# Attention with layer norms, residual, top-k expert gating and feed-forward

A Trainium2 kernel in raw Bass, and a series of changes to it. Each change is traced through the code, then its result is given.

The kernel runs five phases; every change below lies in `combine`, which walks 64 chunks of 1024 pixels with two buffers each for `sum_v`, `sum_r`, `x`, `att`, `x1` and `tn`, chosen by `u`. There the sync queue loads the attention sums and `x`, the GpSimd engine adds the sums into `att[u]`, and the tensor engine projects them into the four banks of `y_ps`. The vector engine's `residual` adds `x[u]` to `y_ps` and writes `x1[u]`, and the layer norm writes `tn[u]`, which the tensor engine transposes for the gate logits. The scalar engine squares and takes roots, stores `x1[u]`, copies the transposes to `tnt` and keeps the logits. Every handover is a semaphore count, several with an initial count that stands for buffers that are free at the start.

## The inputs

The reference program's inputs, by name, type and shape:

~~~text
x: float32 [4, 256, 128, 128]
L0_conv_wq: float32 [256, 256]
L0_conv_wk: float32 [256, 256]
L0_conv_wv: float32 [256, 256]
L0_conv_wo: float32 [256, 256]
L0_conv_rq: float32 [16, 16, 128, 128]
L0_conv_rk: float32 [16, 16, 128, 128]
L0_conv_rv: float32 [16, 16, 128, 128]
L0_conv_Gq: float32 [16, 1, 1, 1]
L0_conv_Gk: float32 [16, 1, 1, 1]
L0_conv_Gv1: float32 [16, 1, 1, 1]
L0_conv_Gv2: float32 [16, 1, 1, 1]
L0_ffn_gate_w: float32 [64, 128]
L0_ffn_gate_b: float32 [64]
L0_ffn_weight1: float32 [64, 129, 512]
L0_ffn_weight2: float32 [64, 513, 128]
~~~

## The kernel

This version passes the check below. Parts that the changes do not touch are left out, as marked.

~~~python
from contextlib import ExitStack
import concourse.bass as bass
from concourse import mybir
P = 128
ALU = mybir.AluOpType
ACT = mybir.ActivationFunctionType
BF16 = mybir.dt.bfloat16
F32 = mybir.dt.float32
U32 = mybir.dt.uint32
AX_X = mybir.AxisListType.X
N, C, H, W = 4, 256, 128, 128
NH = 16
HD = C // NH
PIX = H * W
CHALF = C // P
EXPERTS, TOPK, HID = 64, 8, 512
CONV_EPS, TOKEN_EPS = 1e-6, 1e-5
ROOT = float(C) ** -0.25
BANK = 512
LARGEST = 3.4e38
class Scope:
    def __init__(self, nc, ctx, phase):
        self.nc, self.ctx, self.phase = nc, ctx, phase
    def sb(self, name, shape, dt=F32):
        return self.ctx.enter_context(self.nc.sbuf_tensor(f"{self.phase}_{name}", shape, dt))
    def ps(self, name, shape, dt=F32):
        return self.ctx.enter_context(self.nc.psum_tensor(f"{self.phase}_{name}", shape, dt))
    def sem(self, name):
        return self.ctx.enter_context(self.nc.semaphore(f"{self.phase}_{name}"))
# ... lines 30 to 34 left out
def prepare(nc, d):
    with ExitStack() as ctx:
# ... lines 37 to 55 left out
        def _(sp):
            for m, name in enumerate(("wq", "wk", "wv", "wo")):
                sp.dma_start(w_in[:, m], d[name].rearrange("(a o) c -> o a c", a=CHALF)).then_inc(w_loaded, 16)
            for a in range(CHALF):
                for g in range(P // HD):
                    sp.dma_start(gain_v[g * HD:(g + 1) * HD, a:a + 1],
                                 d["Gv1"][a * (NH // CHALF) + g].rearrange("a b c -> a (b c)").to_broadcast([HD, 1])).then_inc(gains_loaded, 16)
            sp.dma_start(gain_rv[:, :], d["Gv2"].rearrange("h b c e -> (b c e) h").to_broadcast([P, HD])).then_inc(gains_loaded, 16)
            for t, name in enumerate(("Gq", "Gk")):
                sp.dma_start(gain_r[:, t:t + 1], d[name].rearrange("h b c e -> h (b c e)")).then_inc(gains_loaded, 16)
            with sp.Fori(0, NH // 2) as i:
                for u in range(2):
                    sp.wait_ge(rv_turned, 4 * (2 * i + u) + 4)
                    for j in (0, W // 2):
                        sp.dma_start(rv_in[u][j:j + W // 2, :, :], d["rv"][:, bass.ds(2 * i + u, 1), j:j + W // 2].rearrange("c h j w -> (h j) c w")).then_inc(rv_loaded[u], 16)
            sp.wait_ge(w_scaled, CHALF + 3)
            for t in range(2):
                sp.dma_start(d["gain_t"][t], gain_r[:, t:t + 1]).then_inc(stored_w, 16)
            sp.wait_ge(w_copied, 8)
            for m in range(4):
                sp.dma_start(d["w_t"][m].rearrange("(a c) o -> c a o", a=CHALF), w_t[:, m]).then_inc(stored_w, 16)
            sp.wait_ge(stored_w, 96)
        @block.scalar
        def _(act):
            with act.Fori(0, NH // 2) as i:
                for u in range(2):
                    act.wait_ge(rv_copied, 4 * (2 * i + u) + 8)
                    act.dma_start(d["rv_t"][bass.ds(2 * i + u, 1)].rearrange("h w x -> (h w) x"),
                                  rv_out[u][:, :, :].rearrange("w j c -> w (j c)")).then_inc(rv_stored[u], 16)
            for u in range(2):
                act.wait_ge(rv_stored[u], 16 * (NH // 2 + 1))
        @block.vector
        def _(dve):
# ... lines 89 to 93 left out
            for a in range(CHALF):
                dve.tensor_scalar(w_in[:, 2, a], w_in[:, 2, a], gain_v[:, a:a + 1], None, ALU.mult).then_inc(w_scaled, 1)
            for m in range(2):
                dve.tensor_scalar(w_in[:, m], w_in[:, m], ROOT, None, ALU.mult).then_inc(w_scaled, 1)
            dve.tensor_scalar(gain_r[:, :], gain_r[:, :], ROOT, None, ALU.mult).then_inc(w_scaled, 1)
            for b in range(8):
                m, a = b // 2, b % 2
# ... lines 101 to 113 left out
        def _(pool):
            make_identity(pool, ident, ident_zero, ident_ready)
        @block.tensor
        def _(pe):
            pe.sem_inc(rv_turned, 8)
            pe.wait_ge(ident_ready, 1)
            pe.wait_ge(w_scaled, CHALF + 2)
            for b in range(8):
                m, a = b // 2, b % 2
                if b >= 4:
                    pe.wait_ge(w_copied, b - 3)
                for o in range(CHALF):
                    last = pe.transpose(w_ps[:, b % 4, o * P:(o + 1) * P], w_in[:, m, o, a * P:(a + 1) * P], ident[:, :])
                last.then_inc(w_turned, 1)
            with pe.Fori(0, NH // 2) as i:
                for u in range(2):
                    pe.wait_ge(rv_loaded[u], 32 * i + 32)
                    for b in range(4):
                        pe.wait_ge(rv_copied, 4 * (2 * i + u) + b + 1)
                        for c in range(4):
                            last = pe.transpose(rv_ps[:, b, c * P:(c + 1) * P], rv_in[u][:, 4 * b + c, :], ident[:, :])
                        last.then_inc(rv_turned, 1)
ROWS = 8
CHUNK = ROWS * W
NCHUNK = N * PIX // CHUNK
GROUPS = CHALF * ROWS
G = 4
PAIR = 2
class LayerNorm:
    TICKS = 8
    def __init__(self, s, eps):
# ... lines 145 to 148 left out
        self.tick, self.squared, self.rooted = s.sem("ln_tick"), s.sem("ln_squared"), s.sem("ln_rooted")
    def mean_of(self, dve, x, k):
        tick, base = self.tick, self.TICKS * k
        dve.tensor_reduce(self.t[:, :], x, AX_X, ALU.add).then_inc(tick, 1)
        dve.wait_ge(tick, base + 1)
        dve.tensor_scalar(self.mean[:, :], self.t[:, :], -1.0 / W, None, ALU.mult).then_inc(tick, 1)
    def centre(self, dve, x, k):
        tick, base = self.tick, self.TICKS * k
        dve.wait_ge(tick, base + 2)
        return dve.tensor_tensor(self.xc[:, :, :], x, self.mean[:, :].unsqueeze(2).broadcast_to([P, GROUPS, W]), ALU.add)
    def square(self, act, centred, count):
        act.wait_ge(centred, count)
        act.activation(self.sq[:, :, :], self.xc[:, :, :], ACT.Square).then_inc(self.squared, 1)
    def variance(self, dve, k):
        tick, base = self.tick, self.TICKS * k
        dve.wait_ge(self.squared, k + 1)
        dve.tensor_reduce(self.t[:, :], self.sq[:, :, :], AX_X, ALU.add).then_inc(tick, 1)
        dve.wait_ge(tick, base + 3)
        dve.tensor_scalar(self.var[:, :], self.t[:, :], 1.0 / W, self.eps, ALU.mult, ALU.add).then_inc(tick, 1)
    def root(self, act, k):
        act.wait_ge(self.tick, self.TICKS * k + 4)
        act.activation(self.std[:, :], self.var[:, :], ACT.Sqrt).then_inc(self.rooted, 1)
    def scale(self, dve, out, k):
        tick, base = self.tick, self.TICKS * k
        dve.wait_ge(self.rooted, k + 1)
        dve.reciprocal(self.inv[:, :], self.std[:, :]).then_inc(tick, 1)
        dve.wait_ge(tick, base + 5)
        dve.tensor_tensor(self.t[:, :], self.inv[:, :], self.inv[:, :], ALU.mult).then_inc(tick, 1)
        dve.wait_ge(tick, base + 6)
        dve.scalar_tensor_tensor(out=self.t[:, :], in0=self.t[:, :], scalar=-0.5, in1=self.var[:, :], op0=ALU.mult, op1=ALU.mult).then_inc(tick, 1)
        dve.wait_ge(tick, base + 7)
        dve.scalar_tensor_tensor(out=self.inv[:, :], in0=self.t[:, :], scalar=1.5, in1=self.inv[:, :], op0=ALU.add, op1=ALU.mult).then_inc(tick, 1)
        dve.wait_ge(tick, base + 8)
        return dve.tensor_tensor(out, self.xc[:, :, :], self.inv[:, :].unsqueeze(2).broadcast_to([P, GROUPS, W]), ALU.mult)
# ... lines 183 to 190 left out
def project(nc, d):
    with ExitStack() as ctx:
        s = Scope(nc, ctx, "proj")
        TILES = 8
# ... lines 195 to 213 left out
        def _(sp):
            for m in range(2):
                for a in range(CHALF):
                    sp.dma_start(w_qk[:, a, :, m, :], d["w_t"][m, a * P:(a + 1) * P, :].rearrange("c (h e) -> c h e", h=NH)).then_inc(w_loaded, 16)
            sp.dma_start(w_v[:, :, :], d["w_t"][2].rearrange("(a c) o -> c a o", a=CHALF)).then_inc(w_loaded, 16)
            sp.sem_inc(centred, 2)
            with sp.Fori(0, N) as n:
                with sp.Fori(0, H // ROWS // 2) as i:
                    for u in range(2):
                        k = n * (H // ROWS) + i * 2 + u
                        sp.wait_ge(centred, k + 1)
                        for a in range(CHALF):
                            sp.dma_start(x[u][:, a * ROWS:(a + 1) * ROWS, :].rearrange("c i w -> c (i w)"),
                                         x_in[bass.ds(n, 1), :, a, bass.ds((i * 2 + u) * CHUNK, CHUNK)].rearrange("n c x -> (n c) x")).then_inc(x_loaded[u], 16)
        @block.vector
        def _(dve):
            dve.sem_inc(v_done, 8)
            def body(k, u, first, last):
                def normalise(m, v):
                    dve.wait_ge(x_loaded[v], 16 * m + 32 - 16 * v)
                    ln.mean_of(dve, x[v][:, :, :], m)
                    ln.centre(dve, x[v][:, :, :], m).then_inc(centred, 1)
                    ln.variance(dve, m)
                    dve.wait_ge(v_done, 4 * m + 4)
                    ln.scale(dve, xn[v][:, :, :].rearrange("c a (i w) -> c (a i) w", w=W), m).then_inc(xn_ready, 1)
                if first:
                    normalise(0, 0)
                if not last:
                    normalise(k + 1, 1 - u)
            pipelined(dve, NCHUNK, body)
# ... lines 244 to 290 left out
        def _(pe):
            pe.wait_ge(w_loaded, 80)
            with pe.Fori(0, NCHUNK // 2) as i:
                for u in range(2):
                    k = 2 * i + u
                    pe.wait_ge(xn_ready, k + 1)
                    for sub in range(2):
                        for j in range(4):
                            pe.wait_ge(qk_read, TILES * k + 4 * sub + j + 1)
                            for a in range(CHALF):
                                last = pe.matmul(qk_ps[:, j], w_qk[:, a, 4 * j:4 * j + 4].rearrange("c h t e -> c (h t e)"), xn[u][:, a, sub * BANK:(sub + 1) * BANK],
                                                 start=a == 0, stop=a == CHALF - 1)
                            last.then_inc(qk_done, 1)
                        for b in (2 * sub, 2 * sub + 1):
                            pe.wait_ge(v_read, 4 * k + b + 1)
                            for r in range(2):
                                row = 2 * b + r
                                for a in range(CHALF):
                                    last = pe.matmul(v_ps[:, b, r * C:(r + 1) * C], xn[u][:, a, row * W:(row + 1) * W], w_v[:, a, :],
                                                     start=a == 0, stop=a == CHALF - 1)
                            last.then_inc(v_done, 1)
IU = 64
HU = H // IU
UPH = N * HU
UNITS = NH * UPH
BUFS = 4
JG = W // G
JB = BANK // IU
ROUNDS = 2 * JG // JB
PR = 8
PIECES = IU // PR
HR = PR // 2
HALVES = IU // HR
FILLS = IU // 16
HROWS = IU // 2
JT = JG // 2
STORES_G = JG // JT
STORES_R = W // JT
QUARTERS = JG // JB
TURN = 6 * BUFS
def attend(nc, d):
    with ExitStack() as ctx:
# ... lines 333 to 358 left out
        def row_of(p, r):
            return HROWS * (p // (PIECES // 2)) + ROWS * (2 * (p % 2) + r // HR) + HR * (p % (PIECES // 2) // 2) + r % HR
# ... lines 361 to 421 left out
            def before(h, k, ago):
                return (h, k - ago) if k >= ago else (h - 1, k - ago + UPH)
# ... lines 424 to 497 left out
        def _(pe):
# ... lines 499 to 558 left out
            def unit(u, v, parts):
                back2, back1, now, ahead1, ahead2 = parts
                for p in range(PIECES):
                    if p < 6:
                        scores_of(u, p, now, u + 1, v + 1, p + 2, ahead1)
                    else:
                        scores_of(u, p, now, u + 2, v + 2, p - 6, ahead2)
                    if p < 4 and back2:
                        sums_with_v(u - 2, v - 2, 2 + p // 2, p % 2)
                        sums_with_r(u - 2, v - 2, 2 + p // 2, p % 2)
                    if p >= 4 and back1:
                        sums_with_v(u - 1, v - 1, p // 2 - 2, p % 2)
                        sums_with_r(u - 1, v - 1, p // 2 - 2, p % 2)
# ... lines 572 to 578 left out
        def _(act):
# ... lines 580 to 587 left out
            def exp_half(u, v, p):
                act.wait_ge(added, HALVES * u + p + 1)
                for r in range(HR):
                    i = row_of(p // 2, p % 2 * HR + r)
                    last = act.activation(scores[v % BUFS][:, i, :], scores[v % BUFS][:, i, :], ACT.Exp, bias=negmax[v % BUFS][:, i:i + 1], scale=-1.0)
                last.then_inc(exped, 1)
            def read_r(u, b):
# ... lines 595 to 598 left out
            def unit(u, v, parts):
                back2, back1, now, ahead1, ahead2 = parts
                for p in range(PIECES):
                    for half in range(2):
                        if p == 0 and back1:
                            exp_half(u - 1, v - 1, HALVES - 2 + half)
                        if p and now:
                            exp_half(u, v, 2 * p - 2 + half)
                        if half == 0 and p % 2 == 0 and p < 6 and back2:
                            read_r(u - 2, 1 + p // 2)
                        if half == 0 and p == 6 and back1:
                            read_r(u - 1, 0)
                    if p < 6 and ahead1:
                        read_relative(u + 1, v + 1, p + 2)
                    if p >= 6 and ahead2:
                        read_relative(u + 2, v + 2, p - 6)
            for t in range(ROUNDS):
# ... lines 616 to 620 left out
        def _(dve):
            def sums_of(u, v, k):
                dve.wait_ge(exped, HALVES * u + 2 * k + 2)
                dve.tensor_reduce(piece(total[v], k), piece(scores[v], k), AX_X, ALU.add).then_inc(summed, 1)
                dve.wait_ge(summed, PIECES * u + k + 1)
                dve.reciprocal(piece(inverse[v], k), piece(total[v], k)).then_inc(inverted, 1)
            def read_v(u, b):
                dve.wait_ge(v_done, FILLS * u + b + 1)
                if b % 2 == 0:
                    later(dve, v_stored[b // 2], 64 * u)
                dve.tensor_copy(att_v[b // 2][:, b % 2].rearrange("p r w -> p (r w)"), ps[:, 6, :]).then_inc(v_read, 1)
            def add_and_largest(u, v, p):
                dve.wait_ge(own_done, PIECES * u + p + 1)
                if p == 0:
                    dve.wait_ge(rel_read, ROUNDS * u + ROUNDS)
                dve.sem_inc(begun, 1)
                for r in range(PR):
                    i = row_of(p, r)
                    last = dve.tensor_tensor_reduce(out=scores[v][:, i, :], in0=ps[:, 2 * (p % 2) + r // HR, (r % HR) * W:(r % HR + 1) * W], in1=scores[v][:, i, :],
                                                    scale=-1.0, scalar=LARGEST, op0=ALU.add, op1=ALU.min, accum_out=negmax[v][:, i:i + 1])
                    if r % HR == HR - 1:
                        last.then_inc(added, 1)
            BEHIND = 2
            def unit(u, v, parts):
                back2, back1, now, ahead1, ahead2 = parts
                for p in range(PIECES):
                    if now:
                        add_and_largest(u, v, p)
                    if p % 2 == 1 and p < 4 and back2:
                        read_v(u - 2, 2 + p // 2)
                    if p % 2 == 1 and p >= 4 and back1:
                        read_v(u - 1, p // 2 - 2)
                    k = p - BEHIND
                    if k >= 0 and now:
                        sums_of(u, v, k)
                    elif k < 0 and back1:
                        sums_of(u - 1, (v - 1) % BUFS, PIECES + k)
            for half in range(2):
                dve.memset(own[half][:, :, :, :, :], 0.0).then_inc(cleared, 1)
            dve.memset(ps[:, 6:8, :], 0.0).then_inc(cleared, 1)
            units(dve, unit)
        @block.gpsimd
        def _(pool):
            def scale_relative(h, a):
                part = slice(a * JB, (a + 1) * JB)
                pool.wait_ge(rs_loaded[a], 128 * h + 128)
                pool.wait_ge(gain_loaded, 128 * h + 128)
                pool.tensor_tensor(rs[:, part, :], rs[:, part, :], gain[:, :].unsqueeze(2).broadcast_to([P, JB, W]), ALU.mult).then_inc(rs_ready[a], 1)
            def normalise(u, v, p):
                pool.wait_ge(inverted, PIECES * u + p + 1)
                pool.tensor_tensor(piece(scores[v], p), piece(scores[v], p), piece(inverse[v], p).unsqueeze(3).broadcast_to([P, 2, HR, W]),
                                   ALU.mult).then_inc(normed, 1)
            def head(h, last):
                for k in range(UPH):
                    for p in range(PIECES):
                        if k == UPH - 2 and not last and p % 2 == 1:
                            scale_relative(h + 1, p // 2)
                        normalise(UPH * h + k, k % BUFS, p)
            for a in range(QUARTERS):
                scale_relative(0, a)
            with pool.Fori(0, NH - 1) as h:
                head(h, False)
            head(NH - 1, True)
def combine(nc, d):
    with ExitStack() as ctx:
        s = Scope(nc, ctx, "comb")
        PER = H // ROWS
        sum_v = [s.sb(f"sum_v{u}", [P, CHALF, CHUNK]) for u in range(2)]
        sum_r = [s.sb(f"sum_r{u}", [P, CHALF, STORES_R, ROWS, JT]) for u in range(2)]
        x = [s.sb(f"x{u}", [P, CHALF, CHUNK]) for u in range(2)]
        att = [s.sb(f"att{u}", [P, CHALF, CHUNK]) for u in range(2)]
        x1 = [s.sb(f"x1{u}", [P, CHALF, CHUNK]) for u in range(2)]
        tn = [s.sb(f"tn{u}", [P, GROUPS, W]) for u in range(2)]
        tnt = s.sb("tnt", [P, 4, BANK])
        logits = s.sb("logits", [P, P, H])
        wo = s.sb("wo", [P, CHALF, C])
        gate = s.sb("gate", [EXPERTS, W])
        gate_t = s.sb("gate_t", [P, EXPERTS])
        gate_b = s.sb("gate_b", [P, 1])
        ident = s.sb("ident", [P, P])
        top = s.sb("top", [P, TOPK])
        top_at = s.sb("top_at", [P, TOPK], U32)
        neg = s.sb("neg", [P, 1])
        expsum = s.sb("expsum", [P, 1])
        y_ps = s.ps("y_ps", [P, 4, BANK])
        t_ps = s.ps("t_ps", [P, 2, BANK])
        l_ps = s.ps("l_ps", [P, 2, BANK])
        ln = LayerNorm(s, TOKEN_EPS)
        consts_loaded, ident_zero, ident_ready, gate_turned, gate_ready = (s.sem(n) for n in ("consts_loaded", "ident_zero", "ident_ready", "gate_turned", "gate_ready"))
        loaded = [s.sem(f"loaded{u}") for u in range(2)]
        att_ready, y_done, x1_ready, centred, tn_ready = (s.sem(n) for n in ("att_ready", "y_done", "x1_ready", "centred", "tn_ready"))
        turned, tnt_ready, l_done, l_ready = (s.sem(n) for n in ("turned", "tnt_ready", "l_done", "l_ready"))
        x1_stored = [s.sem(f"x1_stored{u}") for u in range(2)]
        cleared, topped, found, negated, summed, cand_stored = (s.sem(n) for n in ("cleared", "topped", "found", "negated", "summed", "cand_stored"))
        block = ctx.enter_context(nc.Block())
        x_in, x1_out = (d[n].rearrange("n (a c) i w -> n c a (i w)", a=CHALF) for n in ("x", "out"))
        DMAS = 2 + 2 + 2
        def images(eng, body, after=None):
            with eng.Fori(0, N) as n:
                body(n * PER, 0, 0)
                body(n * PER + 1, 1, 1)
                with eng.Fori(1, PER // 2 - 1) as i:
                    for u in range(2):
                        body(n * PER + 2 * i + u, u, 2)
                body(n * PER + PER - 2, 0, PER - 2)
                body(n * PER + PER - 1, 1, PER - 1)
                if after:
                    after(n)
        @block.sync
        def _(sp):
            sp.dma_start(wo[:, :, :], d["w_t"][3].rearrange("(a c) o -> c a o", a=CHALF)).then_inc(consts_loaded, 16)
            sp.dma_start(gate[:, :], d["gate_w"]).then_inc(consts_loaded, 16)
            for a in range(CHALF):
                sp.dma_start(gate_b[a * EXPERTS:(a + 1) * EXPERTS, :], d["gate_b"].rearrange("(e z) -> e z", z=1)).then_inc(consts_loaded, 16)
            with sp.Fori(0, N) as n:
                with sp.Fori(0, PER // 2) as i:
                    for u in range(2):
                        at = 2 * i + u
                        k = n * PER + at
                        sp.wait_ge(att_ready, 2 * k + 2)
                        for a in range(CHALF):
                            sp.dma_start(sum_v[u][:, a, :], d["att_v"].rearrange("n (a c) x -> n a c x", a=CHALF)[bass.ds(n, 1), a, :, bass.ds(at * CHUNK, CHUNK)]
                                         .rearrange("n c x -> (n c) x")).then_inc(loaded[u], 16)
                            sp.dma_start(sum_r[u][:, a].rearrange("c g i j -> c g (i j)"),
                                         d["att_r"].rearrange("n (a c) g i j -> n a c g (i j)", a=CHALF)[bass.ds(n, 1), a, :, :, bass.ds(at * ROWS * JT, ROWS * JT)]
                                         .rearrange("n c g x -> (n c) g x")).then_inc(loaded[u], 16)
                        sp.wait_ge(x1_ready, 4 * k + 4)
                        for a in range(CHALF):
                            sp.dma_start(x[u][:, a, :], x_in[bass.ds(n, 1), :, a, bass.ds(at * CHUNK, CHUNK)]
                                         .rearrange("n c x -> (n c) x")).then_inc(loaded[u], 16)
        @block.gpsimd
        def _(pool):
            make_identity(pool, ident, ident_zero, ident_ready)
            pool.sem_inc(att_ready, 4)
            with pool.Fori(0, N * PER // 2) as i:
                for u in range(2):
                    k = 2 * i + u
                    pool.wait_ge(loaded[u], i * 16 * DMAS + 16 * DMAS)
                    pool.wait_ge(y_done, 4 * k + 4)
                    for a in range(CHALF):
                        pool.tensor_tensor(att[u][:, a, :].rearrange("c (i g j) -> c i g j", i=ROWS, g=STORES_R),
                                           sum_v[u][:, a, :].rearrange("c (i g j) -> c i g j", i=ROWS, g=STORES_R),
                                           sum_r[u][:, a].rearrange("c g i j -> c i g j"), ALU.add).then_inc(att_ready, 1)
        @block.tensor
        def _(pe):
            pe.sem_inc(y_done, 8)
            pe.wait_ge(ident_ready, 1)
            pe.wait_ge(consts_loaded, 64)
            pe.transpose(t_ps[:, 0, 0:EXPERTS], gate[:, :], ident[0:EXPERTS, 0:EXPERTS]).then_inc(gate_turned, 1)
            pe.wait_ge(gate_ready, 1)
            def project_out(k, u):
                pe.wait_ge(att_ready, 2 * k + 6)
                for b in range(4):
                    sub, o = b // 2, b % 2
                    pe.wait_ge(x1_ready, 4 * k + b + 5)
                    for a in range(CHALF):
                        last = pe.matmul(y_ps[:, b], wo[:, a, o * P:(o + 1) * P], att[u][:, a, sub * BANK:(sub + 1) * BANK],
                                         start=a == 0, stop=a == CHALF - 1)
                    last.then_inc(y_done, 1)
            def body(k, u, place):
                if place == 0:
                    project_out(k, 0)
                    project_out(k + 1, 1)
                if place < PER - 2:
                    project_out(k + 2, u)
                pe.wait_ge(tn_ready, k + 1)
                for q in range(4):
                    pe.wait_ge(tnt_ready, 4 * k + q + 1)
                    a, rows = q // 2, range(4 * (q % 2), 4 * (q % 2) + 4)
                    for r, i in enumerate(rows):
                        last = pe.transpose(t_ps[:, q % 2, r * P:(r + 1) * P], tn[u][:, a * ROWS + i, :], ident[:, :])
                    last.then_inc(turned, 1)
                pe.wait_ge(tnt_ready, 4 * k + 6)
                for sub in range(2):
                    pe.wait_ge(l_ready, 2 * k + sub + 1)
                    for a in range(CHALF):
                        last = pe.matmul(l_ps[a * EXPERTS:(a + 1) * EXPERTS, sub], gate_t[:, :], tnt[:, 2 * a + sub, :], start=True, stop=True,
                                         tile_position=(0, a * EXPERTS))
                    last.then_inc(l_done, 1)
            images(pe, body)
        @block.vector
        def _(dve):
            dve.sem_inc(x1_ready, 8)
            dve.wait_ge(gate_turned, 1)
            dve.tensor_copy(gate_t[:, :], t_ps[:, 0, 0:EXPERTS]).then_inc(gate_ready, 1)
            def residual(k, u, half_k):
                for b in range(4):
                    sub, o = b // 2, b % 2
                    dve.wait_ge(y_done, 4 * k + b + 9)
                    if b == 0:
                        dve.wait_ge(loaded[u], 8 * DMAS * k - 8 * DMAS * u + 16 * DMAS)
                        dve.wait_ge(x1_stored[u], 16 * k - 16 * u + 32)
                    at = slice(sub * BANK, (sub + 1) * BANK)
                    dve.tensor_tensor(x1[u][:, o, at], y_ps[:, b], x[u][:, o, at], ALU.add).then_inc(x1_ready, 1)
            def body(k, u, place):
                if place == 0:
                    residual(k, 0, 0)
                dve.wait_ge(x1_ready, 4 * k + 12)
                rows = x1[u][:, :, :].rearrange("c a (i w) -> c (a i) w", w=W)
                ln.mean_of(dve, rows, k)
                ln.centre(dve, rows, k).then_inc(centred, 1)
                if place < PER - 1:
                    residual(k + 1, 1 - u, 0)
                ln.variance(dve, k)
                dve.wait_ge(turned, 4 * k + 4)
                ln.scale(dve, tn[u][:, :, :], k).then_inc(tn_ready, 1)
            def best(n):
                dve.wait_ge(l_ready, 2 * PER * n + 2 * PER + 2)
                dve.wait_ge(cand_stored, 48 * n + 48)
                dve.memset(neg[:, :], 0.0).then_inc(cleared, 1)
                every = logits[:, :, :].rearrange("p c i -> p (c i)")
                dve.max(top[:, :], every).then_inc(topped, 1)
                dve.wait_ge(cleared, n + 1)
                dve.wait_ge(topped, n + 1)
                dve.tensor_scalar(neg[:, :], top[:, 0:1], -1.0, None, ALU.mult).then_inc(negated, 1)
                dve.max_index(top_at[:, :], top[:, :], every).then_inc(found, 1)
            images(dve, body, best)
        @block.scalar
        def _(act):
            act.sem_inc(turned, 8)
            act.sem_inc(tnt_ready, 2)
            act.sem_inc(l_ready, 2)
            act.sem_inc(cand_stored, 48)
            for u in range(2):
                act.sem_inc(x1_stored[u], 32)
            act.wait_ge(consts_loaded, 64)
            def keep(k):
                for sub in range(2):
                    act.wait_ge(l_done, 2 * k + sub + 3)
                    row = (k % PER) * ROWS + 4 * sub
                    act.activation(logits[:, :, bass.ds(row, 4)].rearrange("p c i -> p i c"), l_ps[:, sub].rearrange("p (i c) -> p i c", i=4),
                                   ACT.Identity, bias=gate_b[:, :]).then_inc(l_ready, 1)
            def body(k, u, place):
                ln.square(act, centred, k + 1)
                if place:
                    keep(k - 1)
                ln.root(act, k)
                for a in range(CHALF):
                    act.dma_start(x1_out[bass.ds(k // PER, 1), :, a, bass.ds((k % PER) * CHUNK, CHUNK)].rearrange("n c x -> (n c) x"),
                                  x1[u][:, a, :]).then_inc(x1_stored[u], 16)
                for q in range(4):
                    act.wait_ge(turned, 4 * k + q + 9)
                    if q == 0:
                        act.wait_ge(l_done, 2 * k + 2)
                    act.activation(tnt[:, q], t_ps[:, q % 2], ACT.Copy).then_inc(tnt_ready, 1)
                if place == PER - 1:
                    keep(k)
            def exponentials(n):
                act.wait_ge(negated, n + 1)
                act.wait_ge(found, n + 1)
                every = logits[:, :, :].rearrange("p c i -> p (c i)")
                act.activation(every, every, ACT.Exp, bias=neg[:, :], accum_out=expsum[:, :]).then_inc(summed, 1)
                act.wait_ge(summed, n + 1)
                for name, tile in (("cand", top), ("cand_at", top_at), ("cand_sum", expsum)):
                    act.dma_start(d[name][bass.ds(n, 1)].rearrange("n p k -> (n p) k"), tile[:, :]).then_inc(cand_stored, 16)
            act.sem_inc(l_done, 2)
            images(act, body, exponentials)
            act.wait_ge(cand_stored, 48 * N + 48)
            for u in range(2):
                act.wait_ge(x1_stored[u], 32 * (N * PER // 2 + 1))
SLOTS = N * TOPK // 2
COLS = TOPK // 2
TOKENS = N * C * H
SKIP = 2 * TOKENS
def experts(nc, d):
    with ExitStack() as ctx:
        s = Scope(nc, ctx, "exp")
        GE = 8
        HC = HID // P
        cand = s.sb("cand", [EXPERTS, N, 2 * TOPK])
        cand_at = s.sb("cand_at", [EXPERTS, N, 2 * TOPK], U32)
        cand_sum = s.sb("cand_sum", [EXPERTS, N, 2])
        cand_tok = s.sb("cand_tok", [EXPERTS, N, 2 * TOPK])
        order = s.sb("order", [EXPERTS, 2 * TOPK])
        best = s.sb("best", [EXPERTS, N, TOPK])
        best_at = s.sb("best_at", [EXPERTS, N, TOPK], U32)
        best_pos = s.sb("best_pos", [EXPERTS, N, TOPK])
        same = s.sb("same", [EXPERTS, N, TOPK, 2 * TOPK])
        token = s.sb("token", [EXPERTS, N, TOPK])
        off = s.sb("off", [EXPERTS, N, 2 + TOPK])
# ... lines 901 to 907 left out
        dup, index_w, index_wu = s.sb("dup", [P, SLOTS]), s.sb("index_w", [P, SLOTS]), s.sb("index_wu", [P, SLOTS], U32)
        rows = s.sb("rows", [P, SLOTS, W])
        tn = s.sb("tn", [P, SLOTS, W])
        weighted = s.sb("weighted", [P, SLOTS, W])
        result = s.sb("result", [P, SLOTS, W])
# ... lines 913 to 931 left out
        o_ps = [s.ps("o_ps", [P, BANK]), p_ps]
        ln = LayerNorm(s, TOKEN_EPS)
        names = ("loaded", "tick", "ident_zero", "ident_ready", "consts", "offs", "expd", "indexed", "gathered", "centred", "scaled", "pooled_done", "pooled_ready",
                 "bias_turned", "bias_ready", "spread_ready", "index_turned", "index_copied", "group_ready", "hid_done", "hid_biased",
                 "hid_ready", "out_done", "out_ready", "out_turned", "weighted_ready", "equal_ready", "summed", "result_ready", "scattered")
# ... lines 937 to 941 left out
        def _(sp):
            for a in range(2):
                at = slice(a * TOPK, (a + 1) * TOPK)
                half = slice(a * EXPERTS, (a + 1) * EXPERTS)
                sp.dma_start(cand[:, :, at], d["cand"][:, half, :].rearrange("n e k -> e n k")).then_inc(m["loaded"], 16)
                sp.dma_start(cand_at[:, :, at], d["cand_at"][:, half, :].rearrange("n e k -> e n k")).then_inc(m["loaded"], 16)
                sp.dma_start(cand_sum[:, :, a:a + 1], d["cand_sum"][:, half, :].rearrange("n e k -> e n k"), allow_slow_non_contiguous=True).then_inc(m["loaded"], 16)
            sp.dma_start(b1[:, :], d["weight1"][:, W, :]).then_inc(m["loaded"], 16)
            sp.dma_start(b2[:, :], d["weight2"][:, HID, :]).then_inc(m["loaded"], 16)
            sp.sem_inc(m["out_done"], 2)
            with sp.Fori(0, EXPERTS // GE // 2) as i:
                for u in range(2):
                    sp.wait_ge(m["out_done"], 2 * i + u + 1)
                    sp.dma_start(w1[u][:, :, :], d["weight1"][bass.ds((2 * i + u) * GE, GE), 0:W, :].rearrange("e x h -> x e h")).then_inc(w_loaded[u], 16)
                    sp.dma_start(w2[u][:, :, :], d["weight2"][bass.ds((2 * i + u) * GE, GE), 0:HID, :].rearrange("e (p c) o -> p e (c o)", c=HC)).then_inc(w_loaded[u], 16)
        @block.gpsimd
        def _(pool):
            make_identity(pool, ident, m["ident_zero"], m["ident_ready"])
            pool.memset(fold[:, :], 0.0).then_inc(m["consts"], 1)
            pool.memset(earlier[:, :, :], 1.0).then_inc(m["consts"], 1)
            pool.iota(order[:, :], [[1, 2 * TOPK]], base=0, channel_multiplier=0, allow_small_or_imprecise_dtypes=True).then_inc(m["consts"], 1)
            pool.wait_ge(m["consts"], 3)
            for a in range(2):
                pool.affine_select(out=fold[:, :], in_=fold[:, :], compare_op=ALU.not_equal, fill=1.0, base=-a * EXPERTS,
                                   pattern=[[-1, EXPERTS]], channel_multiplier=1).then_inc(m["consts"], 1)
                pool.wait_ge(m["consts"], 4 + a)
            for q in range(COLS):
                pool.affine_select(out=earlier[:, q, :], in_=earlier[:, q, :], compare_op=ALU.is_gt, fill=0.0, base=q * P,
                                   pattern=[[-1, COLS * P]], channel_multiplier=1).then_inc(m["consts"], 1)
            pool.wait_ge(m["indexed"], 1)
            for c in range(SLOTS):
                pool.indirect_dma_start(out=rows[:, c, :], out_offset=None, in_=table,
                                        in_offset=bass.IndirectOffsetOnAxis(ap=index_u[:, c:c + 1], axis=0)).then_inc(m["gathered"], 16)
            for n in range(N):
                pool.wait_ge(m["result_ready"], n + 1)
                for c in range(n * COLS, (n + 1) * COLS):
                    pool.indirect_dma_start(out=table, out_offset=bass.IndirectOffsetOnAxis(ap=index_wu[:, c:c + 1], axis=0), in_=result[:, c, :],
                                            in_offset=None, bounds_check=TOKENS - 1, oob_is_err=False).then_inc(m["scattered"], 16)
            pool.wait_ge(m["scattered"], 16 * SLOTS)
        @block.vector
        def _(dve):
# ... lines 983 to 996 left out
            for n in range(N):
                for a in range(2):
                    at = slice(a * TOPK, (a + 1) * TOPK)
                    done(dve.tensor_scalar(cand_tok[:, n, at], cand_tok[:, n, at], float((n * CHALF + a) * P * H), None, ALU.add))
            done(dve.tensor_copy(best_pos[:, :, :], best_at[:, :, :]))
            for n in range(N):
                shape = [EXPERTS, TOPK, 2 * TOPK]
                done(dve.tensor_tensor(same[:, n], best_pos[:, n, :].unsqueeze(2).broadcast_to(shape), order[:, :].unsqueeze(1).broadcast_to(shape), ALU.is_equal))
                done(dve.tensor_tensor(same[:, n], same[:, n], cand_tok[:, n, :].unsqueeze(1).broadcast_to(shape), ALU.mult))
            done(dve.tensor_reduce(token[:, :, :], same[:, :, :, :], AX_X, ALU.add))
            for k in range(2):
                done(dve.tensor_copy(index[k * EXPERTS:(k + 1) * EXPERTS, :], token[:, :, k::2].rearrange("e n q -> e (n q)")))
            dve.tensor_copy(index_u[:, :], index[:, :]).then_inc(m["indexed"], 1)
            dve.tensor_copy(spread[:, :, :], index[:, :].unsqueeze(2).broadcast_to([P, SLOTS, P])).then_inc(m["spread_ready"], 1)
            dve.wait_ge(m["expd"], 1)
            done(dve.tensor_tensor(z[:, :, :], expo[:, :, 0:2], cand_sum[:, :, :], ALU.mult))
            done(dve.tensor_reduce(zsum[:, :], z[:, :, :], AX_X, ALU.add))
            done(dve.reciprocal(zinv[:, :], zsum[:, :]))
            done(dve.tensor_tensor(prob[:, :, :], expo[:, :, 2:], zinv[:, :].unsqueeze(2).broadcast_to([EXPERTS, N, TOPK]), ALU.mult))
# ... lines 1016 to 1022 left out
            ln.mean_of(dve, rows[:, :, :], 0)
            ln.centre(dve, rows[:, :, :], 0).then_inc(m["centred"], 1)
            ln.variance(dve, 0)
            done(ln.scale(dve, tn[:, :, :], 0))
            dve.tensor_tensor(tn[:, :, :], tn[:, :, :], weight[:, :].unsqueeze(2).broadcast_to([P, SLOTS, W]), ALU.mult).then_inc(m["scaled"], 1)
            dve.wait_ge(m["pooled_done"], 1)
            done(dve.tensor_copy(pooled[:, :, :].rearrange("x e n -> x n e"), p_ps[:, 0:N * EXPERTS].rearrange("x (n e) -> x n e", n=N)))
            dve.wait_ge(m["bias_ready"], 1)
            def give(g, u):
                dve.wait_ge(m["hid_done"], g + 1)
                dve.tensor_copy(pooled_g[u][:, :, :], pooled[:, bass.ds(g * GE, GE), :]).then_inc(m["group_ready"], 1)
            def bias(g, u):
                dve.wait_ge(m["hid_done"], g + 3)
                dve.tensor_tensor(hid_in[u][:, :, :], h_ps[u][:, 0:GE * HC * N].rearrange("p (c n) -> p c n", n=N),
                                  b1_t[:, bass.ds(g * GE, GE), :].rearrange("p e c -> p (e c)").unsqueeze(2).broadcast_to([P, GE * HC, N]), ALU.add).then_inc(m["hid_biased"], 1)
            def finish(g, u):
                dve.wait_ge(m["out_done"], g + 3)
# ... lines 1040 to 1059 left out
            GROUPS_E = EXPERTS // GE
# ... lines 1061 to 1070 left out
            for n in range(N):
                dve.wait_ge(m["out_turned"], n + 1)
                dve.tensor_tensor(weighted[:, n * COLS:(n + 1) * COLS, :], a_ps[:, n, 0:P].unsqueeze(1).broadcast_to([P, COLS, W]),
                                  weight[:, n * COLS:(n + 1) * COLS].unsqueeze(2).broadcast_to([P, COLS, W]), ALU.mult).then_inc(m["weighted_ready"], 1)
            for n in range(N):
                dve.wait_ge(m["summed"], n + 1)
                dve.tensor_tensor(result[:, n * COLS:(n + 1) * COLS, :], a_ps[:, n, :].rearrange("p (c x) -> p c x", c=COLS), rows[:, n * COLS:(n + 1) * COLS, :],
                                  ALU.add).then_inc(m["result_ready"], 1)
        @block.scalar
        def _(act):
            act.wait_ge(m["offs"], 3)
            act.activation(expo[:, :, :], off[:, :, :], ACT.Exp).then_inc(m["expd"], 1)
            ln.square(act, m["centred"], 1)
            ln.root(act, 0)
            with act.Fori(0, EXPERTS // GE // 2) as i:
                for u in range(2):
                    act.wait_ge(m["hid_biased"], 2 * i + u + 1)
                    act.activation(hid[u][:, :, :], hid_in[u][:, :, :], ACT.Gelu).then_inc(m["hid_ready"], 1)
# ... lines 1089 to 1138 left out
PHASES = (prepare, project, attend, combine, experts)
def build(nc, d, phases=PHASES):
    def scratch(name, shape, dt=F32):
        d[name] = nc.dram_tensor(name, shape, dt, kind="Internal").ap()
# ... lines 1143 to 1154 left out
_INS = ["x", "L0_conv_wq", "L0_conv_wk", "L0_conv_wv", "L0_conv_wo", "L0_conv_rq", "L0_conv_rk", "L0_conv_rv",
        "L0_conv_Gq", "L0_conv_Gk", "L0_conv_Gv1", "L0_conv_Gv2",
        "L0_ffn_gate_w", "L0_ffn_gate_b", "L0_ffn_weight1", "L0_ffn_weight2"]
def kernel(**inputs):
# ... lines 1159 to 1164 left out
    for name in _INS:
# ... lines 1166 to 1168 left out
        d[short] = nc.dram_tensor(f"in_{name}_dram", a.shape, _mybir.dt.from_np(a.dtype), kind="ExternalInput").ap()
    d["out"] = nc.dram_tensor("out_0_dram", (N, C, H, W), F32, kind="ExternalOutput").ap()
# ... lines 1171 to 1174 left out
~~~

## The check

Each version is built for the chip and then run in the instruction-level simulator with its race detector on. The run must end, and the outputs must be finite and agree with the reference within bounds. A version can fail by a data race (a PSUM bank conflict among them), a semaphore race, a deadlock, NaN or inf, wrong values, a read of memory that it has not written, or a refusal by the build. The simulator fills memory that was never written with NaN and refuses most reads of bytes that still belong to an earlier tile.

## Change 1, to the kernel above

This one passes the check and is taken as given; a later change starts from it.

~~~diff
--- before.py
+++ after.py
@@ -768,9 +768,10 @@
             pe.wait_ge(consts_loaded, 64)
             pe.transpose(t_ps[:, 0, 0:EXPERTS], gate[:, :], ident[0:EXPERTS, 0:EXPERTS]).then_inc(gate_turned, 1)
             pe.wait_ge(gate_ready, 1)
-            def project_out(k, u):
-                pe.wait_ge(att_ready, 2 * k + 6)
-                for b in range(4):
+            def project_out(k, u, blocks=range(4)):
+                if 0 in blocks:
+                    pe.wait_ge(att_ready, 2 * k + 6)
+                for b in blocks:
                     sub, o = b // 2, b % 2
                     pe.wait_ge(x1_ready, 4 * k + b + 5)
                     for a in range(CHALF):
~~~

## Change 2, to the kernel above

~~~diff
--- before.py
+++ after.py
@@ -810,6 +810,7 @@
                     if b == 0:
                         dve.wait_ge(loaded[u], 8 * DMAS * k - 8 * DMAS * u + 16 * DMAS)
                         dve.wait_ge(x1_stored[u], 16 * k - 16 * u + 32)
+                        dve.wait_ge(tn_ready, k + 1)
                     at = slice(sub * BANK, (sub + 1) * BANK)
                     dve.tensor_tensor(x1[u][:, o, at], y_ps[:, b], x[u][:, o, at], ALU.add).then_inc(x1_ready, 1)
             def body(k, u, place):
~~~

The change makes `residual` in `combine` wait for `tn_ready` to reach `k + 1` before its first write of `x1[u]`. Two things are to be checked: whether every increment of `tn_ready` that this wait needs comes before the `residual` call in the vector engine's own order, and whether all reads of the previous chunk in `x1[u]` have ended when `residual` overwrites it.

`tn_ready` has no initial count and is raised on one line only, `ln.scale(dve, tn[u][:, :, :], k).then_inc(tn_ready, 1)`, which closes the vector engine's `body`. `body` for chunk 0 opens with `residual(k, 0, 0)`, where the new wait asks for 1. The waits before it are met: `y_done` reaches 9, `loaded[0]` reaches 96, and `x1_stored[0]` starts at 32. `tn_ready` is 0, and the line that would make it 1 stands later in the same stream, so the vector engine waits for itself.

Nobody else can help. `x1_ready` stays at its initial 8: the tensor engine finishes the four blocks of chunk 0 and stops in `project_out(k + 1, 1)` for 9, the sync queue stops at chunk 2 for 12, and the scalar engine stops in `ln.square` for `centred` at 1.

The second place was already closed. The store's read is covered by `x1_stored[u]`, and the reads by `mean_of` and `centre` ended before `variance` of that chunk could pass `squared`. The phase stops before any of this matters.

Verdict: it deadlocks.

Result: the version deadlocked.

~~~text
DeadlockException: Deadlock detected!
simulate(): machine quiescent with 15 timeline(s) still parked — deadlock:
  Core 0: DVE waits for an instruction of its own.
  The program has branches, so an instruction said to be still to come may never run.
  Core 0: DVE is stuck at I-29700 (TensorTensor, kernel.py:815): comb_tn_ready (Sem181) is 0 and must be >= 1. DVE I-29782 (TensorTensor, kernel.py:182) would add 1, but comes 36 instructions after this wait, on the same engine; 5 more instructions would add to it.
  Core 0: SP is stuck at I-29110 (DMACopy, kernel.py:749): comb_x1_ready (Sem179) is 8 and must be >= 12. DVE I-29700 (TensorTensor, kernel.py:815) would add 1, but DVE is stuck at it; 23 more instructions would add to it.
[cut]
~~~

## Change 3, on top of change 1

This one passes the check and is taken as given; a later change starts from it.

~~~diff
--- before.py
+++ after.py
@@ -705,10 +705,13 @@
         y_ps = s.ps("y_ps", [P, 4, BANK])
         t_ps = s.ps("t_ps", [P, 2, BANK])
         l_ps = s.ps("l_ps", [P, 2, BANK])
-        ln = LayerNorm(s, TOKEN_EPS)
+        stats = s.sb("stats", [P, GROUPS // 2, 2, 3])
+        var, std, inv, square, shift = (s.sb(n, [P, GROUPS]) for n in ("var", "std", "inv", "square", "shift"))
         consts_loaded, ident_zero, ident_ready, gate_turned, gate_ready = (s.sem(n) for n in ("consts_loaded", "ident_zero", "ident_ready", "gate_turned", "gate_ready"))
         loaded = [s.sem(f"loaded{u}") for u in range(2)]
-        att_ready, y_done, x1_ready, centred, tn_ready = (s.sem(n) for n in ("att_ready", "y_done", "x1_ready", "centred", "tn_ready"))
+        att_ready, y_done, x1_ready, tn_ready = (s.sem(n) for n in ("att_ready", "y_done", "x1_ready", "tn_ready"))
+        measured, var_ready, rooted, inverted, squared, corrected, refined, shifted = (
+            s.sem(n) for n in ("measured", "var_ready", "rooted", "inverted", "squared", "corrected", "refined", "shifted"))
         turned, tnt_ready, l_done, l_ready = (s.sem(n) for n in ("turned", "tnt_ready", "l_done", "l_ready"))
         x1_stored = [s.sem(f"x1_stored{u}") for u in range(2)]
         cleared, topped, found, negated, summed, cand_stored = (s.sem(n) for n in ("cleared", "topped", "found", "negated", "summed", "cand_stored"))
@@ -782,15 +785,15 @@
                 if place == 0:
                     project_out(k, 0)
                     project_out(k + 1, 1)
-                if place < PER - 2:
-                    project_out(k + 2, u)
-                pe.wait_ge(tn_ready, k + 1)
+                pe.wait_ge(tn_ready, k + 3)
                 for q in range(4):
                     pe.wait_ge(tnt_ready, 4 * k + q + 1)
                     a, rows = q // 2, range(4 * (q % 2), 4 * (q % 2) + 4)
                     for r, i in enumerate(rows):
                         last = pe.transpose(t_ps[:, q % 2, r * P:(r + 1) * P], tn[u][:, a * ROWS + i, :], ident[:, :])
                     last.then_inc(turned, 1)
+                    if q % 2 and place < PER - 2:
+                        project_out(k + 2, u, (q - 1, q))
                 pe.wait_ge(tnt_ready, 4 * k + 6)
                 for sub in range(2):
                     pe.wait_ge(l_ready, 2 * k + sub + 1)
@@ -802,6 +805,7 @@
         @block.vector
         def _(dve):
             dve.sem_inc(x1_ready, 8)
+            dve.sem_inc(shifted, 1)
             dve.wait_ge(gate_turned, 1)
             dve.tensor_copy(gate_t[:, :], t_ps[:, 0, 0:EXPERTS]).then_inc(gate_ready, 1)
             def residual(k, u, half_k):
@@ -816,15 +820,28 @@
             def body(k, u, place):
                 if place == 0:
                     residual(k, 0, 0)
+                dve.wait_ge(shifted, k + 1)
                 dve.wait_ge(x1_ready, 4 * k + 12)
-                rows = x1[u][:, :, :].rearrange("c a (i w) -> c (a i) w", w=W)
-                ln.mean_of(dve, rows, k)
-                ln.centre(dve, rows, k).then_inc(centred, 1)
+                rows = x1[u][:, :, :].rearrange("c a (b r w) -> c (a b) w r", r=2, w=W)
+                for g in range(GROUPS // 2):
+                    last = dve.bn_stats(stats[:, g].rearrange("c r m -> c (r m)"), rows[:, g])
+                last.then_inc(measured, 1)
+                dve.wait_ge(measured, k + 1)
+                dve.tensor_scalar(var[:, :].rearrange("c (g r) -> c g r", r=2), stats[:, :, :, 2], 1.0 / W, TOKEN_EPS, ALU.mult, ALU.add).then_inc(var_ready, 1)
                 if place < PER - 1:
                     residual(k + 1, 1 - u, 0)
-                ln.variance(dve, k)
-                dve.wait_ge(turned, 4 * k + 4)
-                ln.scale(dve, tn[u][:, :, :], k).then_inc(tn_ready, 1)
+                dve.wait_ge(rooted, k + 1)
+                dve.wait_ge(tn_ready, k + 2)
+                dve.reciprocal(inv[:, :], std[:, :]).then_inc(inverted, 1)
+                dve.wait_ge(inverted, k + 1)
+                dve.tensor_tensor(square[:, :], inv[:, :], inv[:, :], ALU.mult).then_inc(squared, 1)
+                dve.wait_ge(squared, k + 1)
+                dve.scalar_tensor_tensor(out=square[:, :], in0=square[:, :], scalar=-0.5, in1=var[:, :], op0=ALU.mult, op1=ALU.mult).then_inc(corrected, 1)
+                dve.wait_ge(corrected, k + 1)
+                dve.scalar_tensor_tensor(out=inv[:, :], in0=square[:, :], scalar=1.5, in1=inv[:, :], op0=ALU.add, op1=ALU.mult).then_inc(refined, 1)
+                dve.wait_ge(refined, k + 1)
+                dve.scalar_tensor_tensor(out=shift[:, :].rearrange("c (g r) -> c g r", r=2), in0=stats[:, :, :, 1], scalar=-1.0,
+                                         in1=inv[:, :].rearrange("c (g r) -> c g r", r=2), op0=ALU.mult, op1=ALU.mult).then_inc(shifted, 1)
             def best(n):
                 dve.wait_ge(l_ready, 2 * PER * n + 2 * PER + 2)
                 dve.wait_ge(cand_stored, 48 * n + 48)
@@ -840,6 +857,7 @@
         def _(act):
             act.sem_inc(turned, 8)
             act.sem_inc(tnt_ready, 2)
+            act.sem_inc(tn_ready, 2)
             act.sem_inc(l_ready, 2)
             act.sem_inc(cand_stored, 48)
             for u in range(2):
@@ -852,13 +870,19 @@
                     act.activation(logits[:, :, bass.ds(row, 4)].rearrange("p c i -> p i c"), l_ps[:, sub].rearrange("p (i c) -> p i c", i=4),
                                    ACT.Identity, bias=gate_b[:, :]).then_inc(l_ready, 1)
             def body(k, u, place):
-                ln.square(act, centred, k + 1)
                 if place:
                     keep(k - 1)
-                ln.root(act, k)
+                act.wait_ge(var_ready, k + 1)
+                act.activation(std[:, :], var[:, :], ACT.Sqrt).then_inc(rooted, 1)
                 for a in range(CHALF):
                     act.dma_start(x1_out[bass.ds(k // PER, 1), :, a, bass.ds((k % PER) * CHUNK, CHUNK)].rearrange("n c x -> (n c) x"),
                                   x1[u][:, a, :]).then_inc(x1_stored[u], 16)
+                act.wait_ge(shifted, k + 2)
+                act.wait_ge(turned, 4 * k + 4)
+                for r in range(GROUPS):
+                    last = act.activation(tn[u][:, r, :], x1[u][:, r // ROWS, (r % ROWS) * W:(r % ROWS + 1) * W], ACT.Identity,
+                                          bias=shift[:, r:r + 1], scale=inv[:, r:r + 1])
+                last.then_inc(tn_ready, 1)
                 for q in range(4):
                     act.wait_ge(turned, 4 * k + q + 9)
                     if q == 0:
~~~

## Change 4, on top of change 3

~~~diff
--- before.py
+++ after.py
@@ -771,10 +771,9 @@
             pe.wait_ge(consts_loaded, 64)
             pe.transpose(t_ps[:, 0, 0:EXPERTS], gate[:, :], ident[0:EXPERTS, 0:EXPERTS]).then_inc(gate_turned, 1)
             pe.wait_ge(gate_ready, 1)
-            def project_out(k, u, blocks=range(4)):
-                if 0 in blocks:
-                    pe.wait_ge(att_ready, 2 * k + 6)
-                for b in blocks:
+            def project_out(k, u):
+                pe.wait_ge(att_ready, 2 * k + 6)
+                for b in range(4):
                     sub, o = b // 2, b % 2
                     pe.wait_ge(x1_ready, 4 * k + b + 5)
                     for a in range(CHALF):
@@ -785,6 +784,8 @@
                 if place == 0:
                     project_out(k, 0)
                     project_out(k + 1, 1)
+                if place < PER - 2:
+                    project_out(k + 2, u)
                 pe.wait_ge(tn_ready, k + 3)
                 for q in range(4):
                     pe.wait_ge(tnt_ready, 4 * k + q + 1)
@@ -792,8 +793,6 @@
                     for r, i in enumerate(rows):
                         last = pe.transpose(t_ps[:, q % 2, r * P:(r + 1) * P], tn[u][:, a * ROWS + i, :], ident[:, :])
                     last.then_inc(turned, 1)
-                    if q % 2 and place < PER - 2:
-                        project_out(k + 2, u, (q - 1, q))
                 pe.wait_ge(tnt_ready, 4 * k + 6)
                 for sub in range(2):
                     pe.wait_ge(l_ready, 2 * k + sub + 1)
@@ -815,6 +814,7 @@
                     if b == 0:
                         dve.wait_ge(loaded[u], 8 * DMAS * k - 8 * DMAS * u + 16 * DMAS)
                         dve.wait_ge(x1_stored[u], 16 * k - 16 * u + 32)
+                        dve.wait_ge(tn_ready, k + 1)
                     at = slice(sub * BANK, (sub + 1) * BANK)
                     dve.tensor_tensor(x1[u][:, o, at], y_ps[:, b], x[u][:, o, at], ALU.add).then_inc(x1_ready, 1)
             def body(k, u, place):
~~~

The change moves `project_out(k + 2, u)` back ahead of the `tn_ready` wait as one four-block call, and adds a `tn_ready` wait to `residual`. Two things are to be checked: whether `tn_ready` at `k + 1` in `residual` means that the last activation reading the older chunk in `x1[u]` has finished, and whether the tensor, vector and scalar engines' waits form no cycle.

`act.sem_inc(tn_ready, 2)` gives the initial count, and `last.then_inc(tn_ready, 1)` adds one on the sixteenth activation of a chunk, so chunk j brings it to j + 3. `residual` for chunk k overwrites chunk k - 2, whose count is k + 1, exactly the wait. The Trainium skill's PSUM page says that the scalar engine's queue is strict FIFO, so the sixteenth activation covers the other fifteen. Chunks 0 and 1 ask for 1 and 2, which the initial count meets. `x1_stored[u]` covers the store, and `measured` covers `bn_stats`.

For a cycle, take `residual(k + 1, 1 - u, 0)`, which needs the activations of chunk k - 1. These need `shifted` at k + 1 from the previous vector `body`, `turned` at 4k from transposes through chunk k - 3, and, in `keep`, the logits of chunk k - 2. The tensor engine's `body` for k - 2 calls `project_out` for chunk k, needing `x1_ready` up to 4k + 8, given by `residual` for k - 1. All this lies behind the vector engine.

In `body` k, `project_out(k + 2, u)` needs `x1_ready` up to 4k + 16, given by `residual(k + 1, 1 - u, 0)`, which precedes the `rooted` wait. No circle closes.

Verdict: it passes the check.

Result: the version passed the check.

## Change 5, to the kernel above

~~~diff
--- before.py
+++ after.py
@@ -783,7 +783,7 @@
                     project_out(k + 1, 1)
                 if place < PER - 2:
                     project_out(k + 2, u)
-                pe.wait_ge(tn_ready, k + 1)
+                pe.wait_ge(tn_ready, k + 3)
                 for q in range(4):
                     pe.wait_ge(tnt_ready, 4 * k + q + 1)
                     a, rows = q // 2, range(4 * (q % 2), 4 * (q % 2) + 4)
~~~

The change raises the tensor engine's wait on `tn_ready` before the transposes of chunk `k` from `k + 1` to `k + 3`. Two things are to be checked: whether `tn_ready` reaches `k + 3` without needing `turned` increments that follow this wait, and whether the total of all increments of `tn_ready` covers the value awaited for the last chunk.

`tn_ready` starts at 0 and gains one at each `ln.scale`. Before the transposes of chunk 0 the tensor engine now asks for 3, which needs `ln.scale` of chunk 2. That one waits for `turned` at 4 * 2 + 4 = 12, and 8 is the initial count, so the four groups of transposes behind the tensor engine's wait would have to come first.

The circle closes one chunk sooner. `ln.scale` of chunk 0 raises `tn_ready` to 1. The vector engine goes on to chunk 1, centres it, adds the residual of chunk 2, and stops in `variance` for `squared` at 2. The scalar engine squared chunk 0 only: it is still in `body` of chunk 0, at `act.wait_ge(turned, 4 * k + q + 9)`, wanting 9 with 8 present. The ninth `turned` comes from the first transposes of chunk 0. The tensor engine holds those for `tn_ready`, the vector engine holds `tn_ready` for `squared`, and the scalar engine holds `squared` for `turned`.

The total is short as well: 64 chunks give 64 increments, and chunk 63 would ask for 66. That shortage lies at the far end; the phase stops at chunk 0.

Verdict: it deadlocks.

Result: the version deadlocked.

~~~text
DeadlockException: Deadlock detected!
simulate(): machine quiescent with 6 timeline(s) still parked — deadlock:
  Core 0: ACT waits for PE, PE waits for DVE, DVE waits for ACT.
  The program has branches, so an instruction said to be still to come may never run.
  Core 0: ACT is stuck at I-31986 (FusedRegOps, just before kernel.py:865): comb_turned (Sem182) is 8 and must be >= 9. PE I-29307 (Matmult, kernel.py:791) would add 1, but comes 4 instructions after I-29302, where PE is stuck; 23 more instructions would add to it.
  Core 0: PE is stuck at I-29302 (RegisterAlu, just before kernel.py:791): comb_tn_ready (Sem181) is 1 and must be >= 3. DVE I-29784 (TensorTensor, kernel.py:182) adds 1 on each pass of its loop, and DVE is stuck in that loop at I-29828; 5 more instructions would add to it.
[cut]
~~~
